# The vector engine's step order in the attention phase, with row-max reductions taken up later than the shared plan places them

A Trainium2 kernel in raw Bass, reviewed for correctness before it was run.

## The reference

~~~python
import numpy as np
import jax
import jax.numpy as jnp
def _softmax(x, axis=-1):
    return jax.nn.softmax(x, axis=axis)
def _gelu(x):
    return jax.nn.gelu(x, approximate=True)
def _silu(x):
    return jax.nn.silu(x)
def _sigmoid(x):
    return jax.nn.sigmoid(x)
def _layernorm(x, axis=-1, eps=1e-05):
    m = jnp.mean(x, axis=axis, keepdims=True)
    v = jnp.var(x, axis=axis, keepdims=True)
    return (x - m) / jnp.sqrt(v + eps)
def _scatter_add(tgt, idx, src, axis=0):
    return tgt.at[idx].add(src)
def _segment_sum(src, seg, n):
    return jax.ops.segment_sum(src, seg, n)
kernel_name = 'mk_recurrent_d1_jaxref_r4_8e75fa'
def setup_inputs(seed: int=0):
    np.random.seed(seed)
    _w = jnp.asarray
    def _L0_attn_setup():
        import jax, jax.numpy as jnp
        import numpy as np
        from math import log, sqrt
        B, S, D, H = (2, 512, 256, 16)
        HD = D // H
        NUM_BUCKETS = 32
        MAX_DISTANCE = 128
        ROPE_BASE = 10000.0
        def _rope_cos_sin(seq_len, dim, base):
            inv_freq = 1.0 / base ** (jnp.arange(0, dim, 2, dtype=jnp.float32) / dim)
            t = jnp.arange(seq_len, dtype=jnp.float32)
            freqs = jnp.outer(t, inv_freq)
            emb = jnp.concatenate([freqs, freqs], axis=-1)
            return (jnp.cos(emb), jnp.sin(emb))
        def _rotate_half(t):
            d = t.shape[-1] // 2
            return jnp.concatenate([-t[..., d:], t[..., :d]], axis=-1)
        def _rel_pos_bucket(relative_position, num_buckets, max_distance):
            rp = -jnp.minimum(relative_position, 0)
            max_exact = num_buckets // 2
            is_small = rp < max_exact
            rp_f = jnp.maximum(rp.astype(jnp.float32), 1.0)
            large = max_exact + (jnp.log(rp_f / max_exact) / log(max_distance / max_exact) * (num_buckets - max_exact)).astype(jnp.int32)
            large = jnp.minimum(large, num_buckets - 1)
            return jnp.where(is_small, rp, large)
        key = jax.random.key(seed)
        kx, kq, kk, kv, ko, kr = jax.random.split(key, 6)
        scale = 0.02
        return {'x': jax.random.normal(kx, (B, S, D), dtype=jnp.float32), 'Wq': jax.random.normal(kq, (D, D), dtype=jnp.float32) * scale, 'Wk': jax.random.normal(kk, (D, D), dtype=jnp.float32) * scale, 'Wv': jax.random.normal(kv, (D, D), dtype=jnp.float32) * scale, 'Wo': jax.random.normal(ko, (D, D), dtype=jnp.float32) * scale, 'rel_emb': jax.random.normal(kr, (NUM_BUCKETS, H), dtype=jnp.float32) * scale}
    _L0_attn_in = _L0_attn_setup()
    def _L0_ffn_setup():
        import jax, jax.numpy as jnp
        import numpy as np
        E = 8
        H = 256
        F = 256
        K = 2
        B, T = (2, 256)
        key = jax.random.key(seed)
        k1, k2, k3, k4 = jax.random.split(key, 4)
        return {'hidden_states': jax.random.normal(k1, (B, T, H), dtype=jnp.float32), 'router_weight': jax.random.normal(k2, (E, H), dtype=jnp.float32), 'gate_up_proj': jax.random.normal(k3, (E, 2 * F, H), dtype=jnp.float32), 'down_proj': jax.random.normal(k4, (E, H, F), dtype=jnp.float32)}
    _L0_ffn_in = _L0_ffn_setup()
    _d = {'L0_attn_x': _L0_attn_in['x'], 'L0_attn_Wq': _L0_attn_in['Wq'], 'L0_attn_Wk': _L0_attn_in['Wk'], 'L0_attn_Wv': _L0_attn_in['Wv'], 'L0_attn_Wo': _L0_attn_in['Wo'], 'L0_attn_rel_emb': _L0_attn_in['rel_emb'], 'L0_ffn_router_weight': _L0_ffn_in['router_weight'], 'L0_ffn_gate_up_proj': _L0_ffn_in['gate_up_proj'], 'L0_ffn_down_proj': _L0_ffn_in['down_proj']}
    _x0 = _d['L0_attn_x']
    _d['L0_attn_x'] = jax.random.normal(jax.random.fold_in(jax.random.key(seed), 1), (8, 1024, 256), dtype=_x0.dtype)
    del _x0
    return _d
def reference(L0_attn_x, L0_attn_Wq, L0_attn_Wk, L0_attn_Wv, L0_attn_Wo, L0_attn_rel_emb, L0_ffn_router_weight, L0_ffn_gate_up_proj, L0_ffn_down_proj):
    def _L0_attn_ref(x, Wq, Wk, Wv, Wo, rel_emb):
        import jax, jax.numpy as jnp
        import numpy as np
        from math import log, sqrt
        B, S, D, H = (2, 512, 256, 16)
        HD = D // H
        NUM_BUCKETS = 32
        MAX_DISTANCE = 128
        ROPE_BASE = 10000.0
        def _rope_cos_sin(seq_len, dim, base):
            inv_freq = 1.0 / base ** (jnp.arange(0, dim, 2, dtype=jnp.float32) / dim)
            t = jnp.arange(seq_len, dtype=jnp.float32)
            freqs = jnp.outer(t, inv_freq)
            emb = jnp.concatenate([freqs, freqs], axis=-1)
            return (jnp.cos(emb), jnp.sin(emb))
        def _rotate_half(t):
            d = t.shape[-1] // 2
            return jnp.concatenate([-t[..., d:], t[..., :d]], axis=-1)
        def _rel_pos_bucket(relative_position, num_buckets, max_distance):
            rp = -jnp.minimum(relative_position, 0)
            max_exact = num_buckets // 2
            is_small = rp < max_exact
            rp_f = jnp.maximum(rp.astype(jnp.float32), 1.0)
            large = max_exact + (jnp.log(rp_f / max_exact) / log(max_distance / max_exact) * (num_buckets - max_exact)).astype(jnp.int32)
            large = jnp.minimum(large, num_buckets - 1)
            return jnp.where(is_small, rp, large)
        b, s, d = x.shape
        def heads_split(t):
            return t.reshape(b, s, H, HD).transpose(0, 2, 1, 3)
        q = heads_split(x @ Wq)
        k = heads_split(x @ Wk)
        v = heads_split(x @ Wv)
        cos, sin = _rope_cos_sin(s, HD, ROPE_BASE)
        q = q * cos + _rotate_half(q) * sin
        k = k * cos + _rotate_half(k) * sin
        pos = jnp.arange(s, dtype=jnp.int32)
        rel = pos[None, :] - pos[:, None]
        buckets = _rel_pos_bucket(rel, NUM_BUCKETS, MAX_DISTANCE)
        bias = rel_emb[buckets].transpose(2, 0, 1)[None]
        scores = jnp.einsum('bhqd,bhkd->bhqk', q, k) / sqrt(HD) + bias
        causal = jnp.tril(jnp.ones((s, s), dtype=bool))
        scores = jnp.where(causal, scores, jnp.float32(-1000000000.0))
        attn = jax.nn.softmax(scores, axis=-1)
        ctx = jnp.einsum('bhqk,bhkd->bhqd', attn, v)
        ctx = ctx.transpose(0, 2, 1, 3).reshape(b, s, d)
        return ctx @ Wo
    def _L0_ffn_ref(hidden_states, router_weight, gate_up_proj, down_proj):
        import jax, jax.numpy as jnp
        import numpy as np
        E = 8
        H = 256
        F = 256
        K = 2
        B, T = (2, 256)
        b, t, h_dim = hidden_states.shape
        h = hidden_states.reshape(-1, h_dim)
        logits = h @ router_weight.T
        probs = jax.nn.softmax(logits, axis=-1)
        top_v, top_i = jax.lax.top_k(probs, K)
        top_v = top_v / top_v.sum(axis=-1, keepdims=True)
        combine = (jax.nn.one_hot(top_i, E, dtype=top_v.dtype) * top_v[..., None]).sum(axis=1)
        combine = combine.T
        def body(acc, xs):
            gu, dp, w = xs
            gate, up = jnp.split(h @ gu.T, 2, axis=-1)
            out = jax.nn.silu(gate) * up @ dp.T
            return (acc + w[:, None] * out, None)
        acc0 = jnp.zeros_like(h)
        final, _ = jax.lax.scan(body, acc0, (gate_up_proj, down_proj, combine))
        return final.reshape(b, t, h_dim)
    x = L0_attn_x
    xn = _layernorm(x, axis=-1)
    s = _L0_attn_ref(xn, L0_attn_Wq, L0_attn_Wk, L0_attn_Wv, L0_attn_Wo, L0_attn_rel_emb)
    g = _silu(_L0_ffn_ref(xn, L0_ffn_router_weight, L0_ffn_gate_up_proj, L0_ffn_down_proj))
    x = x + s * g
    return x
_drawn_inputs = setup_inputs
def setup_inputs(seed=0):
    import zlib
    import numpy as np
    out = dict(_drawn_inputs(seed))
    spreads = {}
    factors = {'L0_attn_rel_emb': 3.414}
    for name, (base, spread) in spreads.items():
        noise = np.random.default_rng([zlib.crc32(name.encode()), seed]).standard_normal(out[name].shape)
        drawn = base * np.exp(spread * noise) if base else spread * noise
        out[name] = jnp.asarray(drawn.astype(out[name].dtype))
    for name, factor in factors.items():
        out[name] = (out[name] * factor).astype(out[name].dtype)
    return out
~~~

## The kernel before

This version passed the check below.

Parts that the change does not touch are left out, as marked.

~~~python
from contextlib import ExitStack
import concourse.bass as bass
from concourse import mybir
F32 = mybir.dt.float32
BF16 = mybir.dt.bfloat16
I32 = mybir.dt.int32
U32 = mybir.dt.uint32
ALU = mybir.AluOpType
ACT = mybir.ActivationFunctionType
AX = mybir.AxisListType
P = 128
B, S, D = 8, 1024, 256
H, HD = 16, 16
G = 4
NG = H // G
T = S // P
NT = B * T
KD = D // P
E, F = 8, 256
NU = B * NG
EPS = 1e-5
BIG = 1.0e30
LOWEST = -3.0e38
NBUCKET = 32
NREL = 2 * P + P
QCAP = B * S
NX = 2 * B * S // P + E
DUMMY = E * QCAP
NROW = DUMMY + E * P
QTERM = (0, 0, 0, 1, 1, 2)
KTERM = (0, 1, 2, 0, 1, 0)
NTERM = len(QTERM)
KROWS = NTERM * HD
MROWS = 3
def phase_a(nc, x, cst, xs, xT_dram, slots_dram, dl_dram, fvec_dram, frow_dram, tab, unused):
    with ExitStack() as ctx:
        def sb(name, shape, dt=F32):
            return ctx.enter_context(nc.sbuf_tensor("a_" + name, shape, dt))
        def sem(name):
            return ctx.enter_context(nc.semaphore("a_" + name))
        ps = ctx.enter_context(nc.psum_tensor("a_ps", [P, 8, 512], F32))
# ... lines 42 to 117 left out
        CST = 16 * 7
# ... lines 119 to 188 left out
        def _(act):
            def block_(i, j):
                blk = i * 2 + j
                act.wait_ge(var_ready, blk + 1)
                nc.scalar.activation(sd[:], var[:], ACT.Sqrt).then_inc(sd_ready, 1)
                if not isinstance(i, int):
                    act.wait_ge(xT_stored[j], i * 16)
                for c in range(4):
# ... lines 197 to 206 left out
        def _(v):
            n = [0]
            V = nc.vector
# ... lines 210 to 222 left out
            def block_(i, j):
# ... lines 224 to 241 left out
                seq(V.tensor_tensor(rstd[:], r0[:], r3[:], ALU.mult))
                if not isinstance(i, int):
                    v.wait_ge(scattered[j], i * (16 * 2 * T))
                    v.wait_ge(xnT_psum, blk * 4 - 4)
# ... lines 246 to 264 left out
                for t in range(T):
                    ins = V.tensor_tensor(acum[:, t + 1, :], acum[:, t, :], both[:, t, :], ALU.add)
                    if t < T - 1:
                        seq(ins)
                    else:
                        ins.then_inc(acum_ready, 1)
                v.wait_ge(pos_psum, blk + 1)
# ... lines 272 to 275 left out
                seq(V.tensor_copy(acum[:, 0, :], acum[:, T, :]))
                if not isinstance(i, int):
                    v.wait_ge(slot_stored[j], i * 32)
                for c in range(2):
# ... lines 280 to 288 left out
            with v.Fori(1, B // 2) as i:
                n[0] = 0
                base[0] = i * per + start
                for j in range(2):
                    block_(i, j)
            assert n[0] == per
            n[0] = 0
            base[0] = start + per * (B // 2)
# ... lines 297 to 325 left out
        def _(pe):
            M = nc.tensor
# ... lines 328 to 331 left out
            def block_(i, j):
                blk = i * 2 + j
                past = not isinstance(blk, int) or blk >= 1
                for c in range(4):
                    pe.wait_ge(xn_ready, blk * T + 2 * c + 2)
# ... lines 337 to 366 left out
def phase_b(nc, cst, xs, ys, tab):
    U = 4
    with ExitStack() as ctx:
        def sb(name, shape, dt=F32):
            return ctx.enter_context(nc.sbuf_tensor("b_" + name, shape, dt))
        def sem(name):
            return ctx.enter_context(nc.semaphore("b_" + name))
        ps = ctx.enter_context(nc.psum_tensor("b_ps", [P, 8, 512], F32))
# ... lines 375 to 410 left out
        def _(sp):
# ... lines 412 to 414 left out
            def body(i, j):
                t = i * U + j
                if not fixed(t) or t >= U:
                    sp.wait_ge(xT_psum, t - U + 1)
                row = nc.sync.value_load(tab[0:1, 0, bass.ds(t, 1)], min_val=0, max_val=NROW - P)
# ... lines 420 to 431 left out
        def _(pe):
            M = nc.tensor
            pe.wait_ge(w_loaded, 48)
            def transpose_x(i, jj):
                t, j = i * U + jj, jj % U
                pe.wait_ge(x_loaded[j], (i + jj // U) * 16 + 16)
                if not fixed(t) or t >= 2:
                    pe.wait_ge(xT_ready, t - 1)
                for k in range(KD):
                    ins = M.transpose(xt_ps[:, j % 2, k * P:(k + 1) * P], xt[:, j, k * P:(k + 1) * P], ident[:])
                ins.then_inc(xT_psum, 1)
            def gate_up(t, j, e):
                pe.wait_ge(xT_ready, t + 1)
                if not fixed(t) or t >= 2:
                    pe.wait_ge(h_ready, t - 1)
                for k in range(KD):
# ... lines 448 to 451 left out
            def transpose_h(t, j):
                pe.wait_ge(h_ready, t + 1)
                if not fixed(t) or t >= 2:
                    pe.wait_ge(hT_ready, t - 1)
                for k in range(KD):
                    ins = M.transpose(ht_ps[:, j % 2, k * P:(k + 1) * P], h[:, j % 2, k * P:(k + 1) * P], ident[:])
                ins.then_inc(hT_psum, 1)
            def down(t, j, e):
                pe.wait_ge(hT_ready, t + 1)
                if not fixed(t) or t >= 2:
                    pe.wait_ge(y_ready, t - 1)
                for k in range(KD):
# ... lines 464 to 469 left out
            def body(i, j):
                t = i * U + j
                if not fixed(t) or t < NX - 1:
                    transpose_x(i, j + 1)
                gate_up(t, j, expert(t))
                if not fixed(t) or t >= 1:
                    transpose_h(t - 1, (j - 1) % U)
                if not fixed(t) or t >= 2:
                    down(t - 2, (j - 2) % U, expert(t - 2))
            transpose_x(0, 0)
# ... lines 480 to 484 left out
        def _(act):
            def copy_x(t, j):
                act.wait_ge(xT_psum, t + 1)
                if not fixed(t) or t >= 2:
                    act.wait_ge(gu_psum, t - 1)
                nc.scalar.copy(xT[:, j % 2].rearrange("p k s -> p (k s)"),
                               xt_ps[:, j % 2, 0:D]).then_inc(xT_ready, 1)
            def tanh(t, j):
                act.wait_ge(gu_psum, t + 1)
                if not fixed(t) or t >= 2:
                    act.wait_ge(ga_ready, t - 1)
                nc.scalar.activation(th[:, j % 2, :], gu_ps[:, j % 2, 0:F], ACT.Tanh,
                                     scale=0.5).then_inc(th_ready, 1)
            def copy_h(t, j):
                act.wait_ge(hT_psum, t + 1)
                if not fixed(t) or t >= 2:
                    act.wait_ge(y_psum, t - 1)
                nc.scalar.copy(hT[:, j % 2].rearrange("p k s -> p (k s)"),
                               ht_ps[:, j % 2, 0:F]).then_inc(hT_ready, 1)
            def body(i, j):
                t = i * U + j
                if not fixed(t) or t < NX - 1:
                    copy_x(t + 1, (j + 1) % U)
                tanh(t, j)
                if not fixed(t) or t >= 1:
                    copy_h(t - 1, (j - 1) % U)
            copy_x(0, 0)
# ... lines 512 to 514 left out
        def _(v):
            V = nc.vector
            def swiglu(t, j):
# ... lines 518 to 520 left out
                v.wait_ge(ga_ready, t + 1)
                if not fixed(t) or t >= 2:
                    v.wait_ge(hT_psum, t - 1)
                V.tensor_tensor(h[:, j % 2, :], gu_ps[:, j % 2, F:2 * F], ga[:, j % 2, :],
                                ALU.mult).then_inc(h_ready, 1)
            def copy_y(i, jj):
                t, j = i * U + jj, jj % U
                v.wait_ge(y_psum, t + 1)
                if not fixed(t) or t >= 2:
                    v.wait_ge(y_stored[j % 2], (i * (U // 2) + jj // 2) * 16)
                V.tensor_copy(y[:, j % 2, :], y_ps[:, j % 2, 0:D]).then_inc(y_ready, 1)
            def body(i, j):
                t = i * U + j
                swiglu(t, j)
                if not fixed(t) or t >= 2:
                    copy_y(i, j - 2)
            loop(v, body)
            copy_y(NX // U, -2)
            copy_y(NX // U, -1)
def phase_c(nc, cst, xT_dram, frow_dram, part_dram, ctx_dram):
    with ExitStack() as ctx:
        def sb(name, shape, dt=F32):
            return ctx.enter_context(nc.sbuf_tensor("c_" + name, shape, dt))
        def sem(name):
            return ctx.enter_context(nc.semaphore("c_" + name))
        ps = ctx.enter_context(nc.psum_tensor("c_ps", [P, 8, 512], F32))
        NS = 3
        st_ps = [ps[:, n, :] for n in range(NS)]
        o_ps = ps[:, 3:5].rearrange("p b n -> p (b n)")
        NR = 3
        ring = [ps[:, 5 + n, :] for n in range(NR)]
        PS = 2 * G
        ident = sb("ident", [P, P])
# ... lines 554 to 605 left out
        o_ready = sem("o_ready")
        rs_ready = sem("rs_ready")
        cn_ready = sem("cn_ready")
        cn_stored = [sem(f"cn_stored{n}") for n in range(2)]
        NW = 4
        NSTACK = 6
        def max_items():
            out = []
            for qt in range(T):
                last = (qt + 1) * P
                near = min(last, 512)
                per = 512 // near
                for h0 in range(0, G, per):
                    out.append(("near", qt, h0, per, last - near, near))
                far = last - near
                if far:
                    per = 512 // far if far <= 256 else 1
                    for h0 in range(0, G, per):
                        out.append(("far", qt, h0, per, 0, far))
            return out
        MAXI = max_items()
        NMAX = len(MAXI)
        PROJ = [("proj", p) for p in range(T // 2)]
        QKT = [("qkT", c) for c in range(2)]
        FULL = MAXI[:6] + PROJ + MAXI[6:22] + QKT + MAXI[22:] + [("mT",)]
        NI = len(FULL)
        assert NI % NR == 0 and len(PROJ + QKT) % NR == 0
        PIECES = [(kt, h, c, min(S - kt * P, c + 512))
                  for kt in range(T) for h in range(G) for c in range(0, S - kt * P, 512)]
        NP = len(PIECES)
        UPTO = [sum(1 for p in PIECES if p[0] <= kt) for kt in range(T)]
        assert NP % NS == 0
        def ring_items(with_max, with_proj):
            if with_max and with_proj:
                return FULL
            return MAXI + [("mT",)] if with_max else PROJ + QKT if with_proj else []
        LEAD = 7
        WEIGHT = 400
        def plan(u, with_max, with_proj):
            todo = ring_items(with_max, with_proj)
            early, filling = isinstance(u, int) and u <= 0, isinstance(u, int) and u < 0
            out, n, q = [], 0, 0
            def ring_item():
                nonlocal n
                it = todo[n]
                if it[0] == "mT" and not filling:
                    return
                out.append(("ring", n, it))
                n += 1
            while n < len(todo) and (filling or n < LEAD):
                ring_item()
                if n == 2 and not early:
                    out.append(("last",))
                if n == 5 and not early:
                    out.append(("back",))
                if n == LEAD and not early:
                    out.append(("norm",))
            if filling:
                return out + ([("p1", 0), ("p1", 1)] if with_proj else [])
            if not todo and not early:
                out += [("last",), ("back",), ("norm",)]
            total = sum(S - kt * P + WEIGHT for kt in range(T) for h in range(G))
            done = 0
            second = []
            for kt in range(T):
                for h in range(G):
                    for c in (p for p in PIECES if p[:2] == (kt, h)):
                        out.append(("piece", q, c))
                        q += 1
                    if h == 1 and kt:
                        out.append(("pv", kt - 1))
                    done += S - kt * P + WEIGHT
                    if second and kt * G + h >= second[0]:
                        out += [("p1", 0), ("p1", 1)]
                        second = []
                    at = n
                    while n < len(todo) - 1 and (n - LEAD + 1) * total * MAX_BY <= (len(todo) - 1 - LEAD) * done:
                        if todo[n] == QKT[1]:
                            second = [kt * G + h + 3]
                        ring_item()
                    if todo and at == n == len(todo) - 1 and kt * G + h >= MT_AT:
                        out.append(("ring", n, todo[n]))
                        n += 1
            assert n == len(todo) and q == NP and not second
            return out
        MAX_BY = 0.9
        MT_AT = 0
        def ring_no(u, r):
            return r if isinstance(u, int) and u == -2 else u * NI + (NI + len(PROJ + QKT) + r)
        def run(eng, body):
            body(-2, -1, NG - 2, False, True)
            body(-1, -1, NG - 1, True, True)
            for j in range(NG):
                body(j, 0, j, True, True)
            with eng.Fori(1, B - 1) as i:
                for j in range(NG):
                    body(i * NG + j, i, j, True, True)
            for j in range(NG):
                u = NU - NG + j
                body(u, B - 1, j, u < NU - 1, u < NU - 2)
        def later(u, n):
            return not isinstance(u, int) or u >= n
        block = ctx.enter_context(nc.Block())
        @block.sync
        def _(sp):
            def load_x(b):
                if later(b, 1):
                    sp.wait_ge(v_ready, b * NG * (T // 2))
                sp.dma_start(xT[:], xT_dram[bass.ds(b, 1)].rearrange("o p k s -> (o p) k s")
                             ).then_inc(x_loaded, 16)
            def load_stacks(u, j):
                for n, ready in enumerate((p0_ready, p1_ready, p2_ready)):
                    sp.wait_ge(ready, u * 2 + 2)
                    sp.dma_start(part_dram[n], part[n][:]).then_inc(part_stored, 16)
                sp.wait_ge(part_stored, u * 48 + 48)
                half = G * HD * S
                for stack, terms, at in ((qst, QTERM, 0), (kst, KTERM, half)):
                    t = 0
                    while t < NTERM:
                        step = terms[t + 1] - terms[t] if t + 1 < NTERM else 0
                        n = 1
                        while step >= 0 and t + n < NTERM and terms[t + n] - terms[t + n - 1] == step:
                            n += 1
                        src = bass.AP(tensor=part_dram.tensor, offset=terms[t] * 2 * half + at,
                                      ap=[[step * 2 * half, n], [G * S, HD], [1, G * S]])
                        sp.dma_start(stack[t * HD:(t + n) * HD, j % NG].rearrange("p h s -> p (h s)"),
                                     src).then_inc(stack_loaded[j % 2], 16)
                        t += n
            def load_m(u, j):
                sp.wait_ge(m_ready, u * 3 + 3)
                for n in range(3):
                    sp.dma_start(qst[KROWS + n:KROWS + n + 1, j % NG, :, :].rearrange("o h (q i) -> o (h q) i", i=P),
                                 mpart[n][:]).then_inc(m_loaded, 16)
            def store(u, j, b):
                sp.wait_ge(cn_ready, u + 1)
                sp.dma_start(ctx_dram[bass.ds(b * S, S), j * G * HD:(j + 1) * G * HD]
                             .rearrange("(t p) d -> p t d", p=P), cn[:, j % 2]).then_inc(cn_stored[j % 2], 16)
            load_x(0)
            for dst, name in ((wqkv, "wqkv"), (ident, "ident"), (cos, "cos"), (sin, "sin")):
                sp.dma_start(dst[:], cst[name]).then_inc(w_loaded, 16)
            def body(u, i, j, with_max, with_proj):
                if later(u, 1):
                    store(u - 1, (j - 1) % NG, i if j else i - 1)
                if with_proj:
                    if later(u, -1):
                        sp.wait_ge(stack_loaded[(j + 1) % 2], (i * 2 + (j + 1) // 2 + 1) * 16 * NSTACK)
                    load_stacks(u + 2, (j + 2) % NG)
                    if j == 1 and not (isinstance(i, int) and i == B - 1):
                        load_x(i + 1)
                if with_max:
                    load_m(u + 1, (j + 1) % NG)
            run(sp, body)
            store(NU - 1, NG - 1, B - 1)
            for n in range(2):
                sp.wait_ge(cn_stored[n], 16 * (NU // 2))
        @block.tensor
        def _(pe):
            M = nc.tensor
            def take(u, todo, r):
                k = 0
                if r < NR:
                    if isinstance(u, int) and u == -2:
                        return
                    todo = PROJ + QKT if isinstance(u, int) and u == -1 else FULL
                    r += len(todo)
                    k = -1
                it = todo[r - NR]
                if it[0] == "proj":
                    pe.wait_ge(v_ready, (u + (2 + k)) * (T // 2) + (it[1] + 1))
                elif it[0] == "qkT":
                    pe.wait_ge(flat_ready, (u + (2 + k)) * 2 + (it[1] + 1))
                elif it[0] == "mT":
                    pe.wait_ge(mr_ready, (u + (1 + k)) + 1)
                else:
                    pe.wait_ge(max_done, (u + (1 + k)) * NMAX + (MAXI.index(it) + 1))
            def proj(i, j, p, bank):
                if p == 0 and j % NG == 0:
                    pe.wait_ge(x_loaded, (i + j // NG) * 16 + 16)
                for t in range(2):
                    for k in range(KD):
                        ins = M.matmul(bank[:, t * 256:t * 256 + 3 * G * HD],
                                       xT[:, k, (2 * p + t) * P:(2 * p + t + 1) * P],
                                       wqkv[:, k, j % NG, :], start=(k == 0), stop=(k == KD - 1))
                ins.then_inc(ring_full, 1)
            def qkT(u, c, bank):
                pe.wait_ge(qk_ready, u * 2 + c + 1)
                for t in range(4):
                    ins = M.transpose(bank[:, t * P:(t + 1) * P], qk[:, 4 * c + t, :], ident[:])
                ins.then_inc(ring_full, 1)
            def maxi(u, i, j, it, bank):
                if it == MAXI[0]:
                    pe.wait_ge(stack_loaded[j % 2], (i * 2 + (j // 2 + 1)) * (16 * NSTACK))
                kind, qt, h0, per, k0, keys = it
                for h in range(h0, h0 + per):
                    c = (h - h0) * keys
                    ins = M.matmul(bank[:, c:c + keys], qst[0:KROWS, j % NG, h, qt * P:(qt + 1) * P],
                                   kst[0:KROWS, j % NG, h, k0:k0 + keys], start=True, stop=True)
                ins.then_inc(ring_full, 1)
            def mT(u, bank):
                pe.wait_ge(mx_ready, u + 1)
                M.transpose(bank[0:G * T, 0:P], mx[:], ident[:]).then_inc(ring_full, 1)
# ... lines 807 to 814 left out
            def pv(u, g, kt):
                pe.wait_ge(exped, u * NP + UPTO[kt])
                if kt == 0 and later(u, 1):
                    pe.wait_ge(cn_ready, u)
                q0 = kt * P
                for c0, c1 in ((q0, 512), (max(q0, 512), S)):
                    if c0 >= c1:
                        continue
                    for h in range(G):
                        ins = M.matmul(o_ps[32 * h:32 * h + 32, c0:c1], vst[:, g, kt, h, :],
                                       prob[:, (kt * G + h) % PS, c0 - q0:c1 - q0],
                                       start=(kt == 0), stop=(kt == (3 if c1 == 512 else T - 1)))
                ins.then_inc(pv_done, 1)
            def back(u):
                pe.wait_ge(oT_ready, u + 1)
                for t in range(T):
                    ins = M.transpose(o_ps[:, t * P:(t + 1) * P], oT[:, t * P:(t + 1) * P], ident[:])
                ins.then_inc(o_ready, 1)
            def body(u, i, j, with_max, with_proj):
                todo = ring_items(with_max, with_proj)
                for st in plan(u, with_max, with_proj):
                    if st[0] == "piece":
                        piece(u, j, st[1], *st[2])
                    elif st[0] == "pv":
                        pv(u, j, st[1])
                    elif st[0] == "last":
                        pv(u - 1, (j - 1) % NG, T - 1)
                    elif st[0] == "back":
                        back(u - 1)
                    elif st[0] == "ring":
                        r, it = st[1:]
                        bank = ring[r % NR]
                        take(u, todo, r)
                        if it[0] == "proj":
                            proj(i, j + 2, it[1], bank)
                        elif it[0] == "qkT":
                            qkT(u + 2, it[1], bank)
                        elif it[0] == "mT":
                            mT(u + 1, bank)
                        else:
                            maxi(u + 1, i, j + 1, it, bank)
            pe.wait_ge(w_loaded, 16 * NW)
            pe.wait_ge(kones, 1)
            pe.wait_ge(vones, 2)
            run(pe, body)
            pv(NU - 1, NG - 1, T - 1)
            back(NU - 1)
        @block.vector
        def _(v):
            V = nc.vector
            V.memset(mp[:], LOWEST).then_inc(mp_set, 1)
            v.wait_ge(mp_set, 1)
            V.memset(kst[KROWS:KROWS + MROWS].rearrange("p a h s -> p (a h s)"), 1.0).then_inc(kones, 1)
            v.wait_ge(bias_loaded, 16 * 2 * H)
            def maxi(u, j, it, bank):
                kind, qt, h0, per, k0, keys = it
                bank = bank[:, 0:per * keys].rearrange("p (h k) -> p h k", h=per)
                out = mp[:].rearrange("p (h q) n -> p h q n", h=G)[:, h0:h0 + per, qt, :]
                if kind == "near":
                    wn = min(2 * P, keys)
                    if keys > wn:
                        V.tensor_reduce(out[:, :, 1], bank[:, :, 0:keys - wn], AX.X, ALU.max)
                    else:
                        v.sem_inc(passed, 1)
                    for h in range(per):
                        ins = V.tensor_tensor_reduce(
                            out=bank[:, h, keys - wn:keys], in0=bank[:, h, keys - wn:keys],
                            in1=biasT[:, (j % NG) * G + h0 + h, 2 * P - wn:2 * P],
                            scale=1.0, scalar=LOWEST, op0=ALU.add, op1=ALU.max,
                            accum_out=out[:, h, 0:1])
                else:
                    ins = V.tensor_reduce(out[:, :, 2], bank, AX.X, ALU.max)
                ins.then_inc(max_done, 1)
                if it == MAXI[-1]:
                    v.wait_ge(max_done, u * NMAX + NMAX)
                    V.tensor_reduce(mx[:], mp[:], AX.X, ALU.max).then_inc(mx_ready, 1)
            def mT(u, bank):
                if later(u, 1):
                    v.wait_ge(m_loaded, u * 48)
                src = bank[0:G * T, 0:P]
                V.tensor_scalar(mpart[0][:], src, -1.0, None, ALU.mult).then_inc(m_ready, 1)
                v.wait_ge(m_ready, u * 3 + 1)
                V.scalar_tensor_tensor(out=mr[:], in0=src, scalar=-1.0, in1=mpart[0][:], op0=ALU.mult,
                                       op1=ALU.subtract).then_inc(mr_ready, 1)
                v.wait_ge(mr_ready, u + 1)
                V.tensor_copy(mpart[1][:], mr[:]).then_inc(m_ready, 1)
                v.wait_ge(m_ready, u * 3 + 2)
                V.tensor_tensor(mpart[2][:], mr[:], mpart[1][:], ALU.subtract).then_inc(m_ready, 1)
            def add_bias(u, j, q, kt, h):
                v.wait_ge(st_full, u * NP + q + 1)
                w = min(2 * P, S - kt * P)
                V.tensor_tensor(st_ps[q % NS][:, 0:w], st_ps[q % NS][:, 0:w],
                                bias[:, j * G + h, 0:w], ALU.add).then_inc(biased, 1)
            def norm(u, i, jj):
                j = jj % NG
                v.wait_ge(o_ready, u + 1)
                heads = o_ps.rearrange("p (h z) -> p h z", z=2 * HD)
                V.reciprocal(rs[:], heads[:, :, HD]).then_inc(rs_ready, 1)
                v.wait_ge(rs_ready, u + 1)
                if later(u, 2):
                    v.wait_ge(cn_stored[j % 2], (i * 2 + jj // 2) * 16)
                V.tensor_tensor(cn[:, j % 2].rearrange("p t (h z) -> p (t h) z", z=HD), heads[:, :, 0:HD],
                                rs[:].unsqueeze(2).to_broadcast([P, T * G, HD]), ALU.mult).then_inc(cn_ready, 1)
            def body(u, i, j, with_max, with_proj):
                for st in plan(u, with_max, with_proj):
                    if st[0] == "piece" and st[2][2] == 0:
                        add_bias(u, j, st[1], *st[2][:2])
                    elif st[0] == "norm":
                        norm(u - 1, i, j - 1)
                    elif st[0] == "ring" and st[2][0] not in ("proj", "qkT"):
                        r, it = st[1:]
                        v.wait_ge(ring_full, ring_no(u, r) + 1)
                        if it[0] == "mT":
                            mT(u + 1, ring[r % NR])
                        else:
                            maxi(u + 1, j + 1, it, ring[r % NR])
            run(v, body)
            norm(NU - 1, B - 1, NG - 1)
        @block.scalar
        def _(act):
            for h in range(H):
                act.dma_start(biasT[:, h, :], bass.AP(tensor=frow_dram.tensor, offset=(h * P * 2 + 1) * NREL + P - 1,
                                                      ap=[[2 * NREL - 1, P], [1, 2 * P]])).then_inc(bias_loaded, 16)
            for h in range(H):
                act.dma_start(bias[:, h, :], bass.AP(tensor=frow_dram.tensor, offset=h * P * 2 * NREL + P - 1,
                                                     ap=[[2 * NREL - 1, P], [1, 2 * P]])).then_inc(bias_loaded, 16)
            act.wait_ge(vones, 2)
            def proj(u, j, p, bank):
                src = bank.rearrange("p (t c) -> p t c", t=2)
                w = 2 * G * HD
                at = slice(2 * p, 2 * p + 2)
                nc.scalar.copy(qkf[:, at, :], src[:, :, 0:w]).then_inc(qkf_ready, 1)
                nc.scalar.copy(vst[:, j % NG, at, :, 0:HD],
                               src[:, :, w:w + G * HD].rearrange("p t (h z) -> p t h z", z=HD)).then_inc(v_ready, 1)
            def qkT(u, c, bank):
                at = slice(c * 512, (c + 1) * 512)
                if later(u, 1) and c == 0:
                    act.wait_ge(part_stored, u * 48)
                nc.scalar.copy(part[0][:, at], bank).then_inc(p0_ready, 1)
                nc.scalar.copy(rest[:, at], bank).then_inc(flat_ready, 1)
            def second(u, c):
                act.wait_ge(rest_ready, u * 2 + c + 1)
                nc.scalar.copy(part[1][:, c * 512:(c + 1) * 512],
                               rest[:, c * 512:(c + 1) * 512]).then_inc(p1_ready, 1)
            def piece(u, q, kt, h, c, e):
                if h == 0 and c == 0 and (later(u, 1) or kt >= 2):
                    act.wait_ge(pv_done, u * T + (kt - 1))
                if c == 0:
                    act.wait_ge(biased, u * (T * G) + (kt * G + h + 1))
                else:
                    act.wait_ge(st_full, u * NP + q + 1)
                nc.scalar.activation(prob[:, (kt * G + h) % PS, c:e], st_ps[q % NS][:, 0:e - c],
                                     ACT.Exp).then_inc(exped, 1)
            def copy_o(u):
                act.wait_ge(pv_done, u * T + T)
                nc.scalar.copy(oT[:], o_ps).then_inc(oT_ready, 1)
            def body(u, i, j, with_max, with_proj):
                for st in plan(u, with_max, with_proj):
                    if st[0] == "piece":
                        piece(u, st[1], *st[2])
                    elif st[0] == "last":
                        copy_o(u - 1)
                    elif st[0] == "p1":
                        second(u + 2, st[1])
                    elif st[0] == "ring" and st[2][0] in ("proj", "qkT"):
                        r, it = st[1:]
                        act.wait_ge(ring_full, ring_no(u, r) + 1)
                        if it[0] == "proj":
                            proj(u + 2, j + 2, it[1], ring[r % NR])
                        else:
                            qkT(u + 2, it[1], ring[r % NR])
            run(act, body)
            copy_o(NU - 1)
        @block.gpsimd
        def _(pool):
            nc.gpsimd.memset(vst[:], 0.0).then_inc(vones, 1)
            pool.wait_ge(vones, 1)
            nc.gpsimd.memset(vst[:, :, :, :, HD:HD + 1], 1.0).then_inc(vones, 1)
            pool.wait_ge(w_loaded, 16 * NW)
            def unit(u):
                wh = G * HD // 2
                def halves(a):
                    return a.rearrange("p t (a z) -> p t a z", a=2)
                for c in range(2):
                    at = slice(4 * c, 4 * c + 4)
                    pool.wait_ge(qkf_ready, u * 4 + (2 * c + 2))
                    if later(u, 1) or c:
                        pool.wait_ge(qk_ready, u * 2 + c)
                    nc.gpsimd.tensor_tensor(ra[:], qkf[:, at, :], cos[:, at, :], ALU.mult).then_inc(rope_step, 1)
                    for o in range(2):
                        to, of = slice(o * wh, (o + 1) * wh), slice((1 - o) * wh, (2 - o) * wh)
                        nc.gpsimd.tensor_tensor(halves(rb[:])[:, :, :, to], halves(qkf[:, at, :])[:, :, :, of],
                                                halves(sin[:, at, :])[:, :, :, to], ALU.mult).then_inc(rope_step, 1)
                    pool.wait_ge(rope_step, u * 6 + (3 * c + 3))
                    nc.gpsimd.tensor_tensor(qk[:, at, :], ra[:], rb[:], ALU.add).then_inc(qk_ready, 1)
                for c in range(2):
                    at = slice(c * 512, (c + 1) * 512)
                    pool.wait_ge(flat_ready, u * 2 + (c + 1))
                    nc.gpsimd.tensor_tensor(rest[:, at], rest[:, at], part[0][:, at],
                                            ALU.subtract).then_inc(rest_ready, 1)
                for c in range(2):
                    at = slice(c * 512, (c + 1) * 512)
                    pool.wait_ge(p1_ready, u * 2 + (c + 1))
                    nc.gpsimd.tensor_tensor(part[2][:, at], rest[:, at], part[1][:, at],
                                            ALU.subtract).then_inc(p2_ready, 1)
# ... lines 1020 to 1022 left out
def phase_d(nc, x, cst, ctx_dram, ys, slots_dram, dl_dram, unused, out):
    with ExitStack() as ctx:
        def sb(name, shape, dt=F32):
            return ctx.enter_context(nc.sbuf_tensor("d_" + name, shape, dt))
        def sem(name):
            return ctx.enter_context(nc.semaphore("d_" + name))
        ps = ctx.enter_context(nc.psum_tensor("d_ps", [P, 8, 512], F32))
# ... lines 1030 to 1070 left out
        def old(b, n):
            return not isinstance(b, int) or b >= n
        @block.sync
        def _(sp):
# ... lines 1075 to 1108 left out
        def _(pe):
            M = nc.tensor
# ... lines 1111 to 1143 left out
        def _(v):
            V = nc.vector
# ... lines 1146 to 1174 left out
            def gate(i):
# ... lines 1176 to 1183 left out
                v.wait_ge(fd_ready, i + 1)
                if t == 0 and b >= 2:
                    v.wait_ge(o_stored[b % 2], 16 * (b // 2))
                V.scalar_tensor_tensor(out=ob[:, b % 2, t, :], in0=fd[:, i % 2, :], scalar=0.5,
# ... lines 1188 to 1193 left out
def build(nc, x, cst, out):
    xs = nc.dram_tensor("queue_x", [NROW, D], F32, kind="Internal").ap()
    ys = nc.dram_tensor("tiles_y", [NX * P, D], F32, kind="Internal").ap()
    xT_dram = nc.dram_tensor("xT", [B, P, KD, S], F32, kind="Internal").ap()
    slots_dram = nc.dram_tensor("slots", [B, P, 2 * T], U32, kind="Internal").ap()
    dl_dram = nc.dram_tensor("logit_diff", [B, P, T], F32, kind="Internal").ap()
    fvec_dram = nc.dram_tensor("bias_by_distance", [H, 2, NREL], F32, kind="Internal").ap()
    frow_dram = nc.dram_tensor("bias_rows", [H, P, 2, NREL], F32, kind="Internal").ap()
    part_dram = nc.dram_tensor("parts", [3, P, S], BF16, kind="Internal").ap()
    ctx_dram = nc.dram_tensor("context", [B * S, D], F32, kind="Internal").ap()
    with nc.sbuf_tensor("tile_table", [1, 2, NX], I32) as tab, nc.sbuf_tensor("unused", [P, E], F32) as unused:
# ... lines 1205 to 1245 left out
def kernel(L0_attn_x, L0_attn_Wq, L0_attn_Wk, L0_attn_Wv, L0_attn_Wo, L0_attn_rel_emb,
# ... lines 1247 to 1269 left out
    aps = {n: nc.dram_tensor("in_" + n, a.shape, mybir.dt.from_np(a.dtype), kind="ExternalInput").ap()
           for n, a in data.items()}
    out = nc.dram_tensor("out", [B * S, D], F32, kind="ExternalOutput").ap()
# ... lines 1273 to 1276 left out
~~~

## The change

The tensor, vector and scalar engines in `phase_c` walk the same `plan(...)`. The vector engine currently reaches each row-max item in the same slot where the tensor engine starts filling its bank, so it tends to wait on `ring_full`. The change adds `vector_order`, which holds each near or far item back by `LAG = 1` such items, so that the bias additions and other steps in between run while the bank fills. The queue is flushed at the last max item of a unit, so `mx` and the `mT` step still see every partial maximum.

~~~diff
--- before.py
+++ after.py
@@ -702,8 +702,19 @@
                     body(i * NG + j, i, j, True, True)
             for j in range(NG):
                 u = NU - NG + j
                 body(u, B - 1, j, u < NU - 1, u < NU - 2)
+        LAG = 1
+        def vector_order(plan):
+            queue = []
+            for st in plan:
+                if st[0] == "ring" and st[2][0] in ("near", "far"):
+                    queue.append(st)
+                    while len(queue) > (0 if st[2] == MAXI[-1] else LAG):
+                        yield queue.pop(0)
+                else:
+                    yield st
+            assert not queue
         def later(u, n):
             return not isinstance(u, int) or u >= n
         block = ctx.enter_context(nc.Block())
         @block.sync
@@ -915,9 +926,9 @@
                     v.wait_ge(cn_stored[j % 2], (i * 2 + jj // 2) * 16)
                 V.tensor_tensor(cn[:, j % 2].rearrange("p t (h z) -> p (t h) z", z=HD), heads[:, :, 0:HD],
                                 rs[:].unsqueeze(2).to_broadcast([P, T * G, HD]), ALU.mult).then_inc(cn_ready, 1)
             def body(u, i, j, with_max, with_proj):
-                for st in plan(u, with_max, with_proj):
+                for st in vector_order(plan(u, with_max, with_proj)):
                     if st[0] == "piece" and st[2][2] == 0:
                         add_bias(u, j, st[1], *st[2][:2])
                     elif st[0] == "norm":
                         norm(u - 1, i, j - 1)
~~~

## The check

The check is the build for the chip, then a run in the instruction-level simulator with its race detector on. The run must end, and the outputs must be finite and agree with the reference within bounds. The ways it can end:

A. it passes
B. a data race: two accesses to the same memory (SBUF, PSUM or DRAM) that nothing orders, a PSUM bank conflict among them
C. a semaphore race: a wait that different increments can meet, or an increment or clear that is not ordered with a wait and can change what the wait sees
D. deadlock or hang: instructions wait on each other for ever, whether the build finds the cycle, the simulator stops, or the run times out
E. NaN or inf turns up in an output or on the way
F. wrong values: finite, but they differ from the reference by more than the check allows
G. a read of memory that was never written or still holds another tile's data, or an access out of bounds
H. the build refuses the kernel: no space, an operand or instruction that the hardware rules do not allow, or a check of the builder such as low-precision accumulation
I. the chip stops the program with an error

## The review, before the run

The change touches only the order of vector steps in `phase_c`. No instruction, shape, dtype or semaphore increment changes. The question is whether the moved order still fits the waits of the other engines.

**Counts and order among max items.** The queue is first in, first out, so `max_done` still rises in `MAXI` order and `take`'s count `(u + (1 + k)) * NMAX + (MAXI.index(it) + 1)` names the same item. Each delayed item still waits for its own `ring_no(u, r) + 1`. Safe.

**End of unit.** `MAXI[-1]` drains the queue to 0. The `mx` reduction therefore follows all 38 items, and `mT` comes later in the plan. `assert not queue` holds, also for a plan with no max items. Safe.

**Overwritten banks.** The tensor engine refills a ring bank only after the `take` wait for item r-3. A later vector read only makes it wait longer, so there is no PSUM race and no stale read. `mp` is still written and reduced in the same order, with the `max_done` wait before the reduction and the `ring_full` wait of `mT` after it, so a race there is not newly possible.

**Ring slack against the lag.** This is the least trusted place. `NR = 3`, so the tensor engine at ring item r needs item r-3 finished. The vector engine now finishes a max item only when it reaches the next *max* item in the plan. `FULL = MAXI[:6] + PROJ + MAXI[6:22] + QKT + MAXI[22:] + [("mT",)]` puts `MAXI[5]` at index 5, the four projections at 6 to 9 and `MAXI[6]` at 10. `MAXI[5]` is thus held until position 10, but its bank is wanted at index 8 (`PROJ[2]`).

That matters only if the vector engine must wait on the tensor engine between positions 8 and 10. The plan gives:
- `NMAX` = 1+2+4+4+5+6+8+8 = 38 and `NI` = 45, so `len(todo) - 1` = 44. `total` = 4·(4608+3200) = 31232.
- A ring item n is placed when (n-6)·28108.8 <= 37·done. Each head of kt 0 adds 1424 to `done`.
- After (kt 0, h 0): 52688 admits n = 7 only.
- After h 1: 105376 admits n = 8 and 9. n = 10 needs 112435.
- After h 2: 158064 admits n = 10 and 11.

The order is therefore: pieces 0, 1, ring 7, pieces 2, 3, ring 8, ring 9, pieces 4, 5, ring 10.

Trace at u = 0:
- The fill unit u = -1 has left `max_done` at 38. The vector engine finishes `MAXI[0..4]`, giving 43, and queues `MAXI[5]`.
- It adds the bias for pieces 0 and 2 and skips the projections. It then reaches piece 4 and sits in `v.wait_ge(st_full, u * NP + q + 1)`, which asks for 5.
- The tensor engine passes ring 6 (needs `MAXI[3]`), ring 7 (needs `MAXI[4]`) and pieces 0 to 3. At ring 8, `take` asks for `max_done` >= 1·38 + 6 = 44.
- The count is 43. The sixth max is behind piece 4 in the vector stream, and piece 4 is behind ring 8 in the tensor stream. No other engine increments `max_done` or supplies the missing scores, so neither wait can be met.

**Other places with the same shape.** In the fill unit u = -1 no pieces lie between ring items, so the vector engine walks straight to `MAXI[6]` and releases `MAXI[5]`. That unit ends normally. Around `QKT`, `MAXI[21]` is at 25 and `MAXI[22]` at 28. The gap of 3 equals `NR`: the tensor engine first needs item 25 at position 28, and the vector engine can reach 28. Adjacent max items have a gap of 1. Only the `PROJ` gap of 5 exceeds the ring.

**Numerics, bounds, build.** All are as in the passing version. The generator runs while Python emits code and adds no operand the hardware could refuse. Phases a and b do not see the change.

Chances: A 3%, B 1%, C 1%, D 93%, E 0%, F 1%, G 0%, H 1%, I 0%.

Forecast: D.

## The result

The version deadlocked.

~~~text
DeadlockException: Deadlock detected!
simulate(): machine quiescent with 64 timeline(s) still parked — deadlock:
  core 0 I-10300: parked on SemWait { wait: SyncWait { sync_type: semaphore, id: 156, ant_name: Some("c_ring_full"), wait_mode: sem_ge_imm, wait_value: Some(60), wait_reg: None }, receive_overhead_ns: 8 }
  core 0 I-10301: parked on DeviceAcquire { device: Engine { engine: Activation, component: WAIT_STAGE }, role: OTHER, parts: DeviceParts { mask: 65535, mode: 0 } }
  core 0 I-10303: parked on DeviceAcquire { device: Engine { engine: Activation, component: WAIT_STAGE }, role: OTHER, parts: DeviceParts { mask: 65535, mode: 0 } }
  core 0 I-10304: parked on DeviceAcquire { device: Engine { engine: Activation, component: WAIT_STAGE }, role: OTHER, parts: DeviceParts { mask: 65535, mode: 0 } }
  core 0 I-10306: parked on DeviceAcquire { device: Engine { engine: Activation, component: WAIT_STAGE }, role: OTHER, parts: DeviceParts { mask: 65535, mode: 0 } }
  core 0 I-10308: parked on DeviceAcquire { device: Engine { engine: Activation, component: WAIT_STAGE }, role: OTHER, parts: DeviceParts { mask: 65535, mode: 0 } }
  core 0 I-10310: parked on DeviceAcquire { device: Engine { engine: Activation, component: WAIT_STAGE }, role: OTHER, parts: DeviceParts { mask: 65535, mode: 0 } }
  core 0 I-10312: parked on DeviceAcquire { device: Engine { engine: Activation, component: WAIT_STAGE }, role: OTHER, parts: DeviceParts { mask: 65535, mode: 0 } }
  core 0 I-10314: parked on DeviceAcquire { device: Engine { engine: Activation, component: WAIT_STAGE }, role: OTHER, parts: DeviceParts { mask: 65535, mode: 0 } }
  core 0 I-10322: parked on DeviceAcquire { device: Engine { engine: Activation, component: ISSUE_QUEUE }, role: OTHER, parts: DeviceParts { mask: 65535, mode: 0 } }
  core 0 I-12417: parked on SemWait { wait: SyncWait { sync_type: semaphore, id: 157, ant_name: Some("c_qkf_ready"), wait_mode: sem_ge_reg, wait_value: None, wait_reg: Some("Pool_tmp_12413") }, receive_overhead_ns: 8 }
  core 0 I-14732: parked on DeviceAcquire { device: Engine { engine: DVE, component: WAIT_STAGE }, role: OTHER, parts: DeviceParts { mask: 65535, mode: 0 } }
  core 0 I-14733: parked on DeviceAcquire { device: Engine { engine: DVE, component: WAIT_STAGE }, role: OTHER, parts: DeviceParts { mask: 65535, mode: 0 } }
  core 0 I-14734: parked on DeviceAcquire { device: Engine { engine: DVE, component: WAIT_STAGE }, role: OTHER, parts: DeviceParts { mask: 65535, mode: 0 } }
  core 0
~~~

## The repair

A later version passed the same check. Against the failing version:

~~~diff
--- before.py
+++ after.py
@@ -699,26 +699,29 @@
                 body(j, 0, j, True, True)
             with eng.Fori(1, B - 1) as i:
                 for j in range(NG):
                     body(i * NG + j, i, j, True, True)
             for j in range(NG):
                 u = NU - NG + j
                 body(u, B - 1, j, u < NU - 1, u < NU - 2)
         LAG = 1
         def vector_order(plan):
-            queue = []
+            queue, at = [], 0
             for st in plan:
-                if st[0] == "ring" and st[2][0] in ("near", "far"):
-                    queue.append(st)
-                    while len(queue) > (0 if st[2] == MAXI[-1] else LAG):
-                        yield queue.pop(0)
-                else:
+                if st[0] != "ring":
                     yield st
+                    continue
+                if st[2][0] not in ("proj", "qkT"):
+                    queue.append((at, st))
+                lag = 0 if st[2] in (MAXI[-1], ("mT",)) else LAG
+                while queue and queue[0][0] <= at - lag:
+                    yield queue.pop(0)[1]
+                at += 1
             assert not queue
         def later(u, n):
             return not isinstance(u, int) or u >= n
         block = ctx.enter_context(nc.Block())
         @block.sync
         def _(sp):
             def load_x(b):
                 if later(b, 1):
                     sp.wait_ge(v_ready, b * NG * (T // 2))
~~~

## Why

The fault is in how `vector_order` measures the delay. It holds a max item with `while len(queue) > (0 if st[2] == MAXI[-1] else LAG)`, and only a step of kind "near" or "far" runs that loop. `LAG = 1` therefore means "until the next max item". The tensor engine's ring of `NR = 3` banks counts every ring item, "proj" and "qkT" included.

`FULL` puts `MAXI[5]` at ring index 5, the four projections at 6 to 9 and `MAXI[6]` at 10. The vector engine cannot finish `MAXI[5]` before plan position 10. The tensor engine wants that bank back at ring index 8, because `take` asks for the item three places earlier.

The tool's number names the unit and the item. The activation engine waits for `ring_no(u, r) + 1`, and the message shows `c_ring_full` at 60. With `NI` = 45 and six proj and qkT items, `ring_no(0, r)` is 51 + r. So 60 is u = 0, r = 8, which is `PROJ[2]`.

The plan of unit 0 after its seven leading ring items runs: pieces 0 and 1, ring 7, pieces 2 and 3, rings 8 and 9, pieces 4 and 5, ring 10.

- **Activation** takes its steps in this order. Being parked on ring 8, it has passed the waits of ring 7 and of pieces 0 to 3. So the tensor engine has filled ring 7 and computed pieces 0 to 3, and the vector engine has added the bias for pieces 0 and 2.
- **Tensor**: after piece 3 its next step is ring 8. `take` there waits for `max_done` >= 1·38 + 6 = 44. Its next score piece, 4, stands behind rings 8 and 9.
- **Vector**: it has finished `MAXI[0]` to `MAXI[4]`, so `max_done` is 38 + 5 = 43. After piece 2 it ignores rings 8 and 9 as projections and comes to piece 4, where `add_bias` waits for `st_full` >= 5. `MAXI[5]` comes out of the queue only at ring 10, behind piece 4.

The tensor engine waits for `MAXI[5]`, which the vector engine has placed behind piece 4. The vector engine waits for piece 4, which the tensor engine has placed behind ring 8. Activation starves behind ring 8. The Pool wait on `c_qkf_ready` fits the missing projections, but its value is in a register that is not printed.

The repair replaces the queue length by a ring position. Each item is stored as `(at, st)`, `at += 1` runs for every ring step, and `while queue and queue[0][0] <= at - lag` releases by distance. `MAXI[5]` now comes out at position 6, at `PROJ[0]`, before any piece of unit 0. In general an item leaves one ring position after its own, while its bank is wanted three positions after. No step that the vector engine must finish first lies behind the tensor engine's wait.

This cures the cycle; no wait or check was loosened. The other differences follow from the rewrite. "mT" now passes through the queue, so it needs lag 0 to come out at all. The "proj" and "qkT" steps are no longer yielded, and `body` on the vector engine ignored them already.

The printed part of the message, which is cut off, shows no semaphore wait of the tensor or vector engine. Those two heads are derived from the code, and the tensor engine's `piece` is among the lines left out.

## On a chip

It would hang a chip as well: the cycle lies in the program order of the engines and in real semaphore waits, not in a rule of the checker. The Trainium skill's page "Debugging Trainium Hangs" names an unsatisfiable set of semaphore waits as a cause of kernel hangs, and its TensorE page lets only weight loads move ahead, so no reordering would break the cycle. This was not run on a chip.

## The review in hindsight

The review was right in letter and in place. The deciding step was to set the lag, counted in max items, against the ring, counted in all items: "`MAXI[5]` is thus held until position 10, but its bank is wanted at index 8 (`PROJ[2]`)".

It did not stop at that mismatch. It worked out the piece schedule from `MAX_BY` and `WEIGHT` and found piece 4 between ring 9 and ring 10, which is what turns a late release into a cycle. It also explained why unit -1, with the same gap but no pieces, ends normally.

The printed wait bears this out: `c_ring_full` at 60 is ring item 8 of unit 0, the item the review named. Its figures of 43 against 44 for `max_done` and 5 for `st_full` do not appear in the printed part of the message, but they agree with what Activation had already passed. No real flaw shows.

## What to carry to other kernels

When one engine's steps are delayed relative to a shared schedule, measure the delay in the unit by which the buffers are recycled. A lag of one item of a kind can span many slots if other kinds use the same ring.
For each delayed step, find the point where its buffer is wanted again. Then check that no wait placed before the delayed step on its own engine depends on work the other engine does after that point.
Test the longest gap in the sequence, not the typical one: here the fill unit had the same gap and ended, and the first unit with score pieces between the ring items stopped.
